# A change to a kernel

A Trainium2 kernel in Tile for eight cores. Each change is traced through the code before it is run; then its result is given, and at the end why.

## The inputs

From the reference program:

~~~python
kernel_name = 'mk_conv_preact_d1_conv_nhwc128_6d1b78'
_drawn_inputs = setup_float32
def setup_float32(seed: int = 0):
    np.random.seed(seed)
    _w = jnp.asarray
    def _rec_inputs():
        import jax
        import jax.numpy as jnp
        _gk = jax.random.key(0)
        x = -0.000125 + 0.9999 * jax.random.normal(jax.random.fold_in(_gk, 1), (16, 64, 256, 128), jnp.float32)
        return x
    x = _rec_inputs()
    def _L0_conv_setup():
        import jax, jax.numpy as jnp
        import numpy as np
        NUM_HEAD = 2
        key = jax.random.key(0)
        k1, k2, k3 = jax.random.split(key, 3)
        B, G, L, C = (16, 64, 256, 128)
        x = jax.random.normal(k1, (B, G, L, C), dtype=jnp.float32)
        W_qkv = jax.random.normal(k2, (3 * C, C), dtype=jnp.float32) * C ** (-0.5)
        b_qkv = jax.random.normal(k3, (3 * C,), dtype=jnp.float32) * 0.02
        return {'x': x, 'W_qkv': W_qkv, 'b_qkv': b_qkv}
    _L0_conv_all = _L0_conv_setup()
    _L0_conv_in = {k: v for k, v in _L0_conv_all.items() if k in ('W_qkv', 'b_qkv', )}
    del _L0_conv_all
    return {
        "x": x,
        "L0_conv_W_qkv": _L0_conv_in["W_qkv"],
        "L0_conv_b_qkv": _L0_conv_in["b_qkv"],
    }
def setup_float32(seed=0):
    import zlib
    import numpy as np
    out = dict(_drawn_inputs(seed))
    spreads = {}
    factors = {}
    for name, (base, spread) in spreads.items():
        noise = np.random.default_rng([zlib.crc32(name.encode()), seed]).standard_normal(out[name].shape)
        drawn = base * np.exp(spread * noise) if base else spread * noise
        out[name] = jnp.asarray(drawn.astype(out[name].dtype))
    for name, factor in factors.items():
        out[name] = (out[name] * factor).astype(out[name].dtype)
    return out
def setup_inputs():
    return {k: jnp.asarray(v).astype(jnp.bfloat16) for k, v in setup_float32(0).items()}
~~~

## The kernel

This version passes the check below.

~~~python
import concourse.bass as bass
import concourse.tile as tile
from concourse import mybir
from concourse.libnrt import PhysicalAddress, get_dma_mask_from_physical, logical_to_physical_core_id
from concourse.masks import make_identity
F32 = mybir.dt.float32
BF = mybir.dt.bfloat16
ALU = mybir.AluOpType
ACTF = mybir.ActivationFunctionType
AX = mybir.AxisListType
NC = 8
G8 = [list(range(NC))]
NBATCH = 16
GPC = 8
S = 6
K = 3
V_BUFS = 3
N_UNITS = NBATCH * GPC // 2
rounds = [(0, 1), (1, 2)] + [(u, u + 2) for u in range(2, N_UNITS - 2, 2)] + [(62, 63), (63, 64)]
round_of = {u: r for r, (lo, hi) in enumerate(rounds) for u in range(lo, hi)}
STAT_GROUPS = [[0], [1, 2], [3]] + [[b, b + 1] for b in range(4, NBATCH, 2)]
def input_shard_spec():
    return {}
def kernel(tc, ins, outs):
    nc = tc.nc
    x, W, bqkv = ins["x"], ins["L0_conv_W_qkv"], ins["L0_conv_b_qkv"]
    out = outs[0]
    B, G, L, C = x.shape
    scale = float(C) ** -0.5
    xv = x.rearrange("b g (p j) c -> b p g (j c)", j=2)
    ov = out.rearrange("b g (p j) c -> b p g (j c)", j=2)
    import contextlib
    with contextlib.ExitStack() as st:
        const = st.enter_context(tc.sbuf_pool(name="const", bufs=1))
        work = st.enter_context(tc.sbuf_pool(name="work", bufs=3))
        spool = st.enter_context(tc.sbuf_pool(name="spool", bufs=1))
        small = st.enter_context(tc.sbuf_pool(name="small", bufs=2))
        ps_s = st.enter_context(tc.psum_pool(name="ps_s", bufs=2))
        ps_o = st.enter_context(tc.psum_pool(name="ps_o", bufs=1))
        ps_a = st.enter_context(tc.psum_pool(name="ps_a", bufs=2))
        w_sb = const.tile([128, 3, 128], BF, name="w_sb")
        nc.scalar.dma_start(out=w_sb[:], in_=W.rearrange("(t d) c -> d t c", t=3))
        b_sb = const.tile([3, 128], BF, name="b_sb")
        nc.scalar.dma_start(out=b_sb[:], in_=bqkv.rearrange("(t d) -> t d", t=3))
        bv_row = const.tile([1, 128], BF, name="bv_row")
        nc.scalar.dma_start(out=bv_row[:], in_=bqkv[256:384].rearrange("(o d) -> o d", o=1))
        pid = nc.sync.snap(nc.sync.partition_id())
        g0 = nc.sync.snap(pid * GPC)
        xs = [const.tile([128, GPC, 256], BF, name=f"x{b}") for b in range(NBATCH)]
        for h in range(4):
            nc.sync.dma_start(out=xs[0][:, 2 * h:2 * h + 2, :], in_=xv[0][:, bass.ds(g0 + 2 * h, 2), :])
        is0 = nc.sync.snap(pid == 0)
        def load(b):
            nc.sync.dma_start(out=xs[b][:], in_=xv[b][:, bass.ds(g0, GPC), :])
        load(1)
        load(2)
        def gated_load(b):
            nc.vector.memset(xs[b][0:1, 0, 0:2], 0.0)
            load(b)
        warm = const.tile([128, 512], BF, name="warm")
        nc.vector.memset(warm[:], 0.0)
        ident = const.tile([128, 128], BF, name="ident")
        make_identity(nc, ident[:])
        identf = const.tile([128, 128], F32, name="identf")
        nc.vector.tensor_copy(identf[:], ident[:])
        blk = const.tile([128, 128], F32, name="blk")
        nc.vector.reduce_sum(
            blk[:, 0:32], ident[:].rearrange("p (g e) -> p g e", e=4), axis=AX.X)
        blk2 = const.tile([128, 32, 4], F32, name="blk2")
        nc.vector.tensor_copy(blk2[:], blk[:, 0:32].unsqueeze(2).to_broadcast([128, 32, 4]))
        n_el = float(4 * G * L)
        sel = const.tile([2 * NC, 2], F32, name="sel")
        nc.vector.reduce_sum(sel[:], identf[0:2 * NC, 0:2 * NC].rearrange("p (r t) -> p t r", t=2), axis=AX.X)
        nc.vector.tensor_scalar(sel[:], sel[:], 1.0 / n_el, None, op0=ALU.mult)
        ones_c = const.tile([128, 1], BF, name="ones_c")
        nc.vector.memset(ones_c[:], 1.0)
        ones_r = const.tile([1, 128], BF, name="ones_r")
        nc.vector.memset(ones_r[:], 1.0)
        mhalf = const.tile([128, 16], F32, name="mhalf")
        nc.gpsimd.memset(mhalf[:], -0.5)
        vbufs = []
        for i in range(V_BUFS):
            v = const.tile([128, 4, 2, 65], BF, name=f"v{i}")
            nc.gpsimd.memset(v[:, :, :, 64:65], 1.0)
            vbufs.append(v)
        wT = const.tile([128, 3, 128], BF, name="wT")
        bT = const.tile([128, 3], F32, name="bT")
        bv = const.tile([128, 128], F32, name="bv")
        def prepare_weights():
            pw = ps_a.tile([128, 1024], BF, name="pa", tag="pa")
            for t in range(3):
                nc.tensor.transpose(pw[:, t * 128:(t + 1) * 128], w_sb[:, t, :], ident[:])
            nc.vector.tensor_copy(wT[:].rearrange("p t d -> p (t d)"), pw[:, 0:384])
            pb = ps_a.tile([128, 1024], BF, name="pa", tag="pa")
            nc.tensor.transpose(pb[:, 0:3], b_sb[:], ident[0:3, 0:3])
            nc.vector.tensor_copy(bT[:], pb[:, 0:3])
            pbv = ps_a.tile([128, 512], F32, name="pa", tag="pa")
            nc.tensor.matmul(pbv[:, 0:128], lhsT=ones_r[:], rhs=bv_row[:], start=True, stop=True)
            nc.vector.tensor_copy(bv[:], pbv[:, 0:128])
        mv = const.tile([128, NBATCH, 2], F32, name="mv")
        acc = ps_o.tile([128, 2, 512], F32, name="acc")
        xt = acc[:].rearrange("p n f -> p (n f)").bitcast(BF).rearrange("p (n f) -> p n f", n=2)[:, :, 768:1024]
        SG = {}
        group_of = {b: gi for gi, bs in enumerate(STAT_GROUPS) for b in bs}
        def gram_pe(b):
            gm = ps_a.tile([128, 512], F32, name="pa", tag="pa")
            n = 2 * GPC
            for k in range(n):
                ch = xs[b][:, k // 2, (k % 2) * 128:(k % 2) * 128 + 128]
                nc.tensor.matmul(gm[:, 0:128], lhsT=ch, rhs=ch, start=(k == 0), stop=(k == n - 1), skip_group_check=True)
                nc.tensor.matmul(gm[:, 128:129], lhsT=ch, rhs=ones_c[:], start=False, stop=(k == n - 1), skip_group_check=True)
            SG["gm", b] = gm
        def gram_dve(b):
            gm = SG.pop(("gm", b))
            sm = small.tile([128, 2], F32, name="sm", bufs=4)
            dg = small.tile([128, 128], F32, name="dg")
            nc.vector.tensor_tensor(dg[:], gm[:, 0:128], identf[:], op=ALU.mult)
            nc.vector.tensor_copy(sm[:, 0:1], gm[:, 128:129])
            nc.vector.reduce_sum(sm[:, 1:2], dg[:], axis=AX.X)
            SG["sm", b] = sm
        def group_pe(b):
            pst = ps_a.tile([128, 512], F32, name="pa", tag="pa")
            nc.tensor.matmul(pst[0:2, 0:128], lhsT=SG.pop(("sm", b))[:], rhs=blk2[:].rearrange("p g e -> p (g e)"), start=True, stop=True)
            SG["pst", b] = pst
        def stat_tiles(gi):
            if ("mine", gi) not in SG:
                nb = len(STAT_GROUPS[gi])
                SG["mine", gi] = spool.tile([2, nb, 128], F32, name=f"mine{gi}", tag=f"mine{nb}", bufs=2)
                SG["every", gi] = spool.tile([2 * NC, nb, 128], F32, name=f"every{gi}", tag=f"every{nb}", bufs=2)
        def group_dve(b):
            gi = group_of[b]
            bs = STAT_GROUPS[gi]
            i = bs.index(b)
            stat_tiles(gi)
            nc.vector.tensor_copy(SG["mine", gi][:, i, :], SG.pop(("pst", b))[0:2, 0:128])
        def send_stats(gi):
            mine, every = SG["mine", gi], SG["every", gi]
            with tc.collective(replica_groups=G8, shared_outs=[every[:]], sems=1, stream="stat") as cc:
                inc = cc.remote_dma_broadcast_einops(
                    every[:].rearrange("p n f -> p (n f)"), mine[:].rearrange("p n f -> p (n f)"),
                    remote_sem=cc.sems[0], repeat="R p f -> S (R p) f")
                cc.wait_inc(cc.sems[0], inc, acquire=[every[:]])
        def stats_pe(gi):
            every, bs = SG["every", gi], STAT_GROUPS[gi]
            for i in range(len(bs)):
                nc.tensor.matmul(acc[:, 1, 330 + 2 * i:332 + 2 * i], lhsT=every[:, i, :], rhs=sel[:], start=True, stop=True)
        def stats_fin(gi):
            bs = STAT_GROUPS[gi]
            nb = len(bs)
            m = small.tile([128, nb, 2], F32, name="m", tag=f"m{nb}")
            nc.vector.tensor_copy(m[:].rearrange("p n t -> p (n t)"), acc[:, 1, 330:330 + 2 * nb])
            eng = nc.gpsimd
            var = small.tile([128, nb], F32, name="var", tag=f"var{nb}")
            eng.tensor_tensor(var[:], m[:, :, 0], m[:, :, 0], op=ALU.mult)
            eng.tensor_tensor(var[:], m[:, :, 1], var[:], op=ALU.subtract)
            eng.tensor_scalar(var[:], var[:], 0.0, 1e-5, op0=ALU.max, op1=ALU.add)
            eng.tensor_tensor(mv[:, bs[0]:bs[0] + nb, 1], var[:], mhalf[:, 0:nb], op=ALU.pow)
            eng.tensor_copy(mv[:, bs[0]:bs[0] + nb, 0], m[:, :, 0])
        def finish_stats(gi):
            stats_pe(gi)
            stats_fin(gi)
        rz_all = const.tile([128, N_UNITS, 8], F32, name="rz_all")
        T = {}
        def tr(u):
            if u >= N_UNITS:
                return
            b, p = u // 4, u % 4
            for i in range(4):
                nc.tensor.transpose(xt[:, i // 2, (i % 2) * 128:(i % 2) * 128 + 128], xs[b][:, 2 * p + i // 2, (i % 2) * 128:(i % 2) * 128 + 128], ident[:])
        def norm(u):
            if u >= N_UNITS:
                return
            b = u // 4
            xn = work.tile([128, 512], BF, name="xn", bufs=4)
            nc.vector.tensor_scalar(xn[:].rearrange("p (n f) -> p n f", n=2), xt, mv[:, b, 0:1], mv[:, b, 1:2], op0=ALU.subtract, op1=ALU.mult)
            T["xn", u] = xn
        def k_pe(u):
            if u >= N_UNITS:
                return
            pk = ps_a.tile([128, 512], F32, name="pa", tag="pa")
            nc.tensor.matmul(pk[:], lhsT=wT[:, 1, :], rhs=T["xn", u][:], start=True, stop=True)
            T["pk", u] = pk
        def q_pe(u):
            if u >= N_UNITS:
                return
            pq = ps_a.tile([128, 512], F32, name="pa", tag="pa")
            nc.tensor.matmul(pq[:], lhsT=wT[:, 0, :], rhs=T["xn", u][:], start=True, stop=True)
            T["pq", u] = pq
        def k_act(u):
            if u >= N_UNITS:
                return
            k = work.tile([128, 512], BF, name="k")
            nc.scalar.activation(k[:], T.pop(("pk", u))[:], ACTF.Identity, bias=bT[:, 1:2])
            T["k", u] = k
        def q_dve(u):
            if u >= N_UNITS:
                return
            q = work.tile([128, 512], BF, name="q")
            nc.vector.tensor_scalar(q[:], T.pop(("pq", u))[:], bT[:, 0:1], None, op0=ALU.add)
            T["q", u] = q
        def v_pe(u):
            if u >= N_UNITS:
                return
            xn = T.pop(("xn", u))
            pv = ps_a.tile([128, 512], F32, name="pa", tag="pa")
            for i in range(4):
                nc.tensor.matmul(pv[:, i * 128:(i + 1) * 128], lhsT=xn[:, i * 128:(i + 1) * 128], rhs=wT[:, 2, :], start=True, stop=True)
            T["pv", u] = pv
        def v_dve(u):
            if u >= N_UNITS:
                return
            v = vbufs[u % V_BUFS]
            nc.vector.tensor_tensor(
                v[:, :, :, 0:64], T.pop(("pv", u))[:].rearrange("p (i h c) -> p i h c", i=4, h=2),
                bv[:].rearrange("p (o h c) -> p o h c", o=1, h=2).to_broadcast([128, 4, 2, 64]), op=ALU.add)
        def score(u, n):
            if u >= N_UNITS:
                return
            q, k = T["q", u], T["k", u]
            s = ps_s.tile([128, 2, 2, 256], F32, name="s")
            for m in range(2):
                for h in range(2):
                    nc.tensor.matmul(
                        s[:, h, m, :], lhsT=k[h * 64:h * 64 + 64, n * 256 + m * 128:n * 256 + m * 128 + 128],
                        rhs=q[h * 64:h * 64 + 64, n * 256:n * 256 + 256], start=True, stop=True)
            T["s", u, n] = s
        def expo(u, n):
            if u >= N_UNITS:
                return
            p = work.tile([128, 2, 2, 256], BF, name="p", bufs=4)
            nc.scalar.activation(p[:], T.pop(("s", u, n))[:], ACTF.Exp, scale=scale)
            T["p", u, n] = p
        def attend(u, n):
            if not 0 <= u < N_UNITS:
                return
            p, v = T.pop(("p", u, n)), vbufs[u % V_BUFS]
            for j in range(2):
                for h in range(2):
                    g = j * 2 + h
                    for m in range(2):
                        nc.tensor.matmul(
                            acc[:, n, g * 65:g * 65 + 65], lhsT=p[:, h, m, j * 128:j * 128 + 128],
                            rhs=v[:, n * 2 + m, h, :], start=(m == 0), stop=(m == 1))
        ov4 = acc[:, :, 0:260].rearrange("p n (g e) -> p n g e", e=65)
        def rz_of(u):
            return rz_all[:, u, :].rearrange("p (n g o) -> p n g o", n=2, o=1)
        def recip(u):
            if 0 <= u < N_UNITS:
                nc.vector.reciprocal(rz_of(u), ov4[:, :, :, 64:65])
        def divide(u):
            if 0 <= u < N_UNITS:
                t = work.tile([128, 2, 4, 64], F32, name="t", bufs=4)
                nc.vector.tensor_tensor(t[:], ov4[:, :, :, 0:64], rz_of(u).to_broadcast([128, 2, 4, 64]), op=ALU.mult)
                T["t", u] = t
        def residual(u):
            if not 0 <= u < N_UNITS:
                return
            b, pr = u // 4, u % 4
            r = round_of[u]
            lo = rounds[r][0]
            if u == lo:
                T["ot", r] = work.tile([128, 1024], BF, name="ot", bufs=4)
            if u == N_UNITS - 1:
                check_range(len(CHUNKS) - 1)
                nc.vector.memset(T["ot", r][:, 513:514], 1.0)
                nc.vector.tensor_reduce(T["ot", r][:, 512:513], okc[:], axis=AX.X, op=ALU.min)
            o_t = T["ot", r]
            nc.gpsimd.tensor_tensor(
                o_t[:, (u - lo) * 512:(u - lo + 1) * 512], T.pop(("t", u))[:].rearrange("p n g c -> p (n g c)"),
                xs[b][:, 2 * pr:2 * pr + 2, :].rearrange("p n f -> p (n f)"), op=ALU.add)
            if u == rounds[r][1] - 1:
                send_round(r, T["ot", r])
        recv = [[const.tile([128, 1024], BF, name=f"recv{s}_{k}") for k in range(NC - 1)] for s in range(S)]
        last_recv = recv[(len(rounds) - 1) % S]
        for t in last_recv:
            nc.gpsimd.memset(t[:, 512:514], 1.0)
        CHUNKS = [(0, 32), (32, 56), (56, 64)]
        okc = const.tile([128, len(CHUNKS)], F32, name="okc")
        def check_range(i):
            lo, hi = CHUNKS[i]
            z = rz_all[:, lo:hi, :].rearrange("p u e -> p (u e)")
            n = (hi - lo) * 8
            ge = small.tile([128, 256], F32, name="ge", bufs=1)
            nc.vector.tensor_scalar(ge[:, 0:n], z, 1e-25, None, op0=ALU.is_ge)
            nc.vector.scalar_tensor_tensor(ge[:, 0:n], z, 1e25, ge[:, 0:n], op0=ALU.is_le, op1=ALU.mult)
            nc.vector.tensor_reduce(okc[:, i:i + 1], ge[:, 0:n], axis=AX.X, op=ALU.min)
        piggy = {}
        open_cc = []
        def open_rounds(c):
            rs_all = [r for r in range(c * K, min(c * K + K, len(rounds)))]
            gis = [piggy[r] for r in rs_all if r in piggy]
            for gi in gis:
                stat_tiles(gi)
            outs_ = [t[:] for r in rs_all for t in recv[r % S]] + [SG["every", gi][:] for gi in gis]
            cm = tc.collective(replica_groups=G8, shared_outs=outs_, sems=len(rs_all) + len(gis), stream=f"d{c % 2}", alternate_barrier_sems=True)
            cc = cm.__enter__()
            sem = {("r", r): cc.sems[i] for i, r in enumerate(rs_all)}
            sem.update({("s", gi): cc.sems[len(rs_all) + i] for i, gi in enumerate(gis)})
            open_cc.append((cm, cc, sem, outs_))
        def send_round(r, o_t):
            cm, cc, sem, outs_ = open_cc[-1]
            lo, hi = rounds[r]
            b, p0, w = lo // 4, lo % 4, (hi - lo) * 512
            rs = recv[r % S]
            gi = piggy.get(r)
            if gi is not None:
                mine, every = SG["mine", gi], SG["every", gi]
                inc = cc.remote_dma_broadcast_einops(
                    every[:].rearrange("p n f -> p (n f)"), mine[:].rearrange("p n f -> p (n f)"),
                    remote_sem=sem["s", gi], repeat="R p f -> S (R p) f")
                cc.wait_inc(sem["s", gi], inc, acquire=[every[:]])
            for arm in tc.SwitchCoreId([mybir.EngineType.Pool], n=128):
                rank = arm.logical % NC
                if rank == 0:
                    if r % K == 0:
                        cc.wait_entry_barrier(synchronizes=outs_)
                    n = 0
                    for lg in range(1, NC):
                        src = logical_to_physical_core_id(arm.logical + lg, 0, trn_type="TRN2")
                        n += bin(get_dma_mask_from_physical(src, arm.pa.phys)).count("1")
                    cc.wait_inc(sem["r", r], n, acquire=[t[:] for t in rs])
                else:
                    root = logical_to_physical_core_id(arm.logical - rank, 0, trn_type="TRN2")
                    mask = get_dma_mask_from_physical(arm.pa.phys, root)
                    sw = w + (2 if r == len(rounds) - 1 else 0)
                    cc.remote_dma(rs[rank - 1][:, 0:sw], o_t[:, 0:sw], remote_sem=sem["r", r],
                                  pid=PhysicalAddress.from_phys(root).pnc, routing_id=arm.pa.rid, dma_engine_mask=mask)
            if r % K == K - 1 or r == len(rounds) - 1:
                cm.__exit__(None, None, None)
                if r != len(rounds) - 1:
                    open_rounds(r // K + 1)
            ng = 2 * (hi - lo)
            step = min(ng, 4)
            for k in range(NC):
                src = (o_t if k == 0 else rs[k - 1])[:, 0:w].rearrange("p (n f) -> p n f", f=256)
                gs = k * GPC + 2 * p0
                for i in range(0, ng, step):
                    nc.sync.dma_start(out=ov[b][:, gs + i:gs + i + step, :], in_=src[:, i:i + step, :], cond=is0)
        ET = mybir.EngineType
        dve_todo, end_todo = {}, {}
        def at(todo, u, f, *args):
            todo.setdefault(u, []).append(lambda: f(*args))
        def plan(gi, units, at_unit, fin):
            (r,) = [i for i, (lo, hi) in enumerate(rounds) if hi == at_unit]
            piggy[r] = gi
            for b, u in zip(STAT_GROUPS[gi], units):
                at(end_todo, u, gram_pe, b)
                at(end_todo, u, gram_dve, b)
                at(end_todo, u + 1, group_pe, b)
                at(end_todo, u + 1, group_dve, b)
            at(end_todo, fin, stats_pe, gi)
            at(end_todo, fin, stats_fin, gi)
        plan(2, [1], 4, 7)
        plan(3, [3, 5], 8, 11)
        plan(4, [7, 11], 14, 18)
        plan(5, [15, 19], 24, 27)
        plan(6, [23, 27], 32, 35)
        plan(7, [31, 35], 40, 43)
        plan(8, [39, 43], 48, 51)
        at(dve_todo, 53, check_range, 0)
        at(dve_todo, 58, check_range, 1)
        loads = {u: u + 11 for u in range(NBATCH - 11)}
        def warm_up(n):
            wp = ps_s.tile([128, 2, 2, 256], F32, name="s")
            for _ in range(n):
                nc.tensor.matmul(wp[:, 0, :, :].rearrange("p m l -> p (m l)"), lhsT=warm[:, 0:128], rhs=warm[:], start=True, stop=True)
        with tc.manual_schedule(engines={ET.PE, ET.Activation, ET.DVE, ET.Pool}):
            warm_up(10)
            gram_pe(0)
            warm_up(2)
            gram_dve(0)
            group_pe(0)
            group_dve(0)
            send_stats(0)
            for b in range(3, 7):
                gated_load(b)
            prepare_weights()
            tr(0)
            gram_pe(1)
            gram_dve(1)
            warm_up(2)
            group_pe(1)
            group_dve(1)
            gram_pe(2)
            gram_dve(2)
            warm_up(2)
            group_pe(2)
            group_dve(2)
            warm_up(2)
            finish_stats(0)
            send_stats(1)
            warm_up(4)
            norm(0)
            for b in range(7, 11):
                gated_load(b)
            k_pe(0)
            q_pe(0)
            k_act(0)
            tr(1)
            q_dve(0)
            norm(1)
            score(0, 0)
            score(0, 1)
            tr(2)
            k_pe(1)
            q_pe(1)
            k_act(1)
            q_dve(1)
            norm(2)
            v_pe(0)
            v_dve(0)
            tr(3)
            q_pe(2)
            q_dve(2)
            norm(3)
            v_pe(1)
            v_dve(1)
            k_pe(2)
            open_rounds(0)
            for u in range(N_UNITS):
                if u == 1:
                    finish_stats(1)
                    norm(4)
                if u in loads:
                    gated_load(loads[u])
                expo(u, 0)
                expo(u, 1)
                k_act(u + 2)
                score(u + 1, 0)
                if u == 0:
                    attend(u, 0)
                    attend(u, 1)
                    recip(u)
                    divide(u)
                score(u + 1, 1)
                tr(u + 4)
                q_pe(u + 3)
                v_pe(u + 2)
                if u > 0:
                    norm(u + 4)
                q_dve(u + 3)
                if u > 0:
                    attend(u, 0)
                    attend(u, 1)
                    recip(u)
                    divide(u)
                v_dve(u + 2)
                for todo in (dve_todo, end_todo):
                    for f in todo.get(u, ()):
                        f()
                k_pe(u + 3)
                residual(u)
        fl = ps_a.tile([128, 512], F32, name="pa", tag="pa")
        flags = [T["ot", len(rounds) - 1]] + last_recv
        for i, t in enumerate(flags):
            nc.tensor.matmul(fl[0:1, 0:1], lhsT=t[:, 512:513], rhs=ones_c[:], start=(i == 0), stop=(i == NC - 1))
        bad = const.tile([1, 1], mybir.dt.int32, name="bad")
        nc.vector.tensor_scalar(bad[:], fl[0:1, 0:1], 128.0 * NC - 0.5, None, op0=ALU.is_lt)
        bad_reg = nc.values_load(bad[0:1, 0:1], min_val=0, max_val=1)
        with tc.If(bad_reg != 0):
            with tc.For_i(0, B, 1) as ib:
                mvb = small.tile([128, 1, 2], F32, name="mvb", bufs=1)
                nc.vector.tensor_copy(mvb[:], mv[:, bass.ds(ib, 1), :])
                with tc.For_i(0, G, 1) as ig:
                    safe_row(nc, work, small, ps_s, ps_a, xv, ov, ib, ig, mvb, ident, wT, bT, bv, scale)
def safe_row(nc, work, small, ps_s, ps_a, xv, ov, ib, ig, mvb, ident, wT, bT, bv, scale):
    xf = work.tile([128, 1, 1, 256], BF, name="sx", tag="k")
    nc.sync.dma_start(out=xf[:], in_=xv.rearrange("b p g f -> p b g f")[:, bass.ds(ib, 1), bass.ds(ig, 1), :])
    x = xf[:].rearrange("p b g f -> p (b g f)")
    px = ps_a.tile([128, 1024], BF, name="pa", tag="pa")
    for j in range(2):
        nc.tensor.transpose(px[:, j * 128:j * 128 + 128], x[:, j * 128:j * 128 + 128], ident[:])
    xn = work.tile([128, 256], BF, name="sxn", tag="xn", bufs=4)
    nc.vector.tensor_scalar(xn[:], px[:, 0:256], mvb[:, 0, 0:1], mvb[:, 0, 1:2], op0=ALU.subtract, op1=ALU.mult)
    qk = work.tile([128, 2, 256], BF, name="sqk", tag="q")
    pq = ps_a.tile([128, 512], F32, name="pa", tag="pa")
    for t in range(2):
        nc.tensor.matmul(pq[:, t * 256:t * 256 + 256], lhsT=wT[:, t, :], rhs=xn[:], start=True, stop=True)
        nc.vector.tensor_scalar(qk[:, t, :], pq[:, t * 256:t * 256 + 256], bT[:, t:t + 1], None, op0=ALU.add)
    v = work.tile([128, 2, 128], BF, name="sv", tag="ot", bufs=4)
    pv = ps_a.tile([128, 512], F32, name="pa", tag="pa")
    for j in range(2):
        nc.tensor.matmul(pv[:, j * 128:j * 128 + 128], lhsT=xn[:, j * 128:j * 128 + 128], rhs=wT[:, 2, :], start=True, stop=True)
        nc.vector.tensor_tensor(v[:, j, :], pv[:, j * 128:j * 128 + 128], bv[:], op=ALU.add)
    s = ps_s.tile([128, 4, 256], F32, name="s")
    for j in range(2):
        for h in range(2):
            hs = slice(h * 64, h * 64 + 64)
            nc.tensor.matmul(s[:, h * 2 + j, :], lhsT=qk[hs, 0, j * 128:j * 128 + 128], rhs=qk[hs, 1, :], start=True, stop=True)
    top = small.tile([128, 4], F32, name="stop", bufs=1)
    nc.vector.reduce_max(top[:], s[:], axis=AX.X)
    nc.vector.tensor_scalar(top[:], top[:], -scale, None, op0=ALU.mult)
    p = work.tile([128, 4, 256], BF, name="sp", tag="p", bufs=4)
    for e in range(4):
        nc.scalar.activation(p[:, e, :], s[:, e, :], ACTF.Exp, scale=scale, bias=top[:, e:e + 1])
    z = small.tile([128, 4], F32, name="sz", bufs=1)
    nc.vector.reduce_sum(z[:], p[:], axis=AX.X)
    nc.vector.reciprocal(z[:], z[:])
    pT = work.tile([128, 8, 128], BF, name="spT", tag="p", bufs=4)
    pp = ps_a.tile([128, 1024], BF, name="pa", tag="pa")
    for e in range(4):
        for m in range(2):
            nc.tensor.transpose(pp[:, (e * 2 + m) * 128:(e * 2 + m + 1) * 128], p[:, e, m * 128:m * 128 + 128], ident[:])
    nc.vector.tensor_copy(pT[:].rearrange("p e f -> p (e f)"), pp[:])
    po = ps_a.tile([128, 512], F32, name="pa", tag="pa")
    for e in range(4):
        for m in range(2):
            nc.tensor.matmul(po[:, (e % 2 * 2 + e // 2) * 64:(e % 2 * 2 + e // 2) * 64 + 64], lhsT=pT[:, e * 2 + m, :], rhs=v[:, m, (e // 2) * 64:(e // 2) * 64 + 64], start=(m == 0), stop=(m == 1))
    t = work.tile([128, 4, 64], F32, name="st", tag="t", bufs=4)
    nc.vector.tensor_tensor(
        t[:].rearrange("p (j h) c -> p j h c", h=2), po[:, 0:256].rearrange("p (j h c) -> p j h c", j=2, h=2),
        z[:].rearrange("p (h j o) -> p j h o", h=2, o=1).to_broadcast([128, 2, 2, 64]), op=ALU.mult)
    o = work.tile([128, 1, 1, 256], BF, name="so", tag="k")
    nc.vector.tensor_tensor(o[:].rearrange("p b g f -> p (b g f)"), t[:].rearrange("p e c -> p (e c)"), x, op=ALU.add)
    nc.sync.dma_start(out=ov.rearrange("b p g f -> p b g f")[:, bass.ds(ib, 1), bass.ds(ig, 1), :], in_=o[:])
~~~

## The check

Each version is built for the chip and then run in the instruction-level simulator with its race detector on. The run must end, and the outputs must be finite and agree with the reference within bounds. A version can fail by a data race, a semaphore race, a deadlock, NaN or inf, wrong values, a read of memory that it has not written, or a refusal by the build. The simulator fills memory that was never written with NaN and refuses most reads of bytes that still belong to an earlier tile. Tile gives a tile its slot at its first write; tiles of one tag take their slots in the order in which the code first writes them, while other ready work may be reordered; a deadlock over slots is found when the kernel is built. The race detector takes semaphore waits and drains, with what follows from them, as order. Queue order serves between TensorE's matmuls and transposes, except in the row-tile case below; on another engine it does not order a compute instruction's write after an earlier compute instruction's read, whatever the distance. It also counts as data races, when nothing orders them, two engines on one PSUM bank and 32-partition quadrant, reads included; two matmuls from different row tiles of one tiling mode into one bank and quadrant; and two Pool instructions in which different Q7 cores both read or both write the same 16 partitions, the cores being counted from each operand's start partition. A wait on an engine's compute instruction covers its earlier compute instructions. Most reads of SBUF or PSUM bytes last written under another tensor's name are refused, padding included.

## Change 1, to the kernel above

~~~diff
--- before.py
+++ after.py
@@ -161,18 +161,21 @@
             stats_fin(gi)
         rz_all = const.tile([128, N_UNITS, 8], F32, name="rz_all")
         T = {}
+        INS = {}
         def tr(u):
             if u >= N_UNITS:
                 return
             b, p = u // 4, u % 4
             for i in range(4):
-                nc.tensor.transpose(xt[:, i // 2, (i % 2) * 128:(i % 2) * 128 + 128], xs[b][:, 2 * p + i // 2, (i % 2) * 128:(i % 2) * 128 + 128], ident[:])
+                one = nc.tensor.transpose(xt[:, i // 2, (i % 2) * 128:(i % 2) * 128 + 128], xs[b][:, 2 * p + i // 2, (i % 2) * 128:(i % 2) * 128 + 128], ident[:])
+                for each in INS.get("od", ()):
+                    tc.declare_no_dep(one.ins, each.ins, reason="xt and the columns of O and Z are disjoint")
         def norm(u):
             if u >= N_UNITS:
                 return
             b = u // 4
             xn = work.tile([128, 512], BF, name="xn", bufs=4)
-            nc.vector.tensor_scalar(xn[:].rearrange("p (n f) -> p n f", n=2), xt, mv[:, b, 0:1], mv[:, b, 1:2], op0=ALU.subtract, op1=ALU.mult)
+            INS['norm'] = nc.vector.tensor_scalar(xn[:].rearrange("p (n f) -> p n f", n=2), xt, mv[:, b, 0:1], mv[:, b, 1:2], op0=ALU.subtract, op1=ALU.mult)
             T["xn", u] = xn
         def k_pe(u):
             if u >= N_UNITS:
@@ -238,19 +241,23 @@
                 for h in range(2):
                     g = j * 2 + h
                     for m in range(2):
-                        nc.tensor.matmul(
+                        one = nc.tensor.matmul(
                             acc[:, n, g * 65:g * 65 + 65], lhsT=p[:, h, m, j * 128:j * 128 + 128],
                             rhs=v[:, n * 2 + m, h, :], start=(m == 0), stop=(m == 1))
+                        tc.declare_no_dep(one.ins, INS["norm"].ins, reason="xt and the columns of O and Z are disjoint")
+                        for each in INS.get("od", ()):
+                            tc.add_manual_dep(one.ins, each.ins.name, mybir.DependencyInfo(
+                                mybir.DependencyClass.Sync, mybir.DependencyReason.DATA), reason="O and Z were read")
         ov4 = acc[:, :, 0:260].rearrange("p n (g e) -> p n g e", e=65)
         def rz_of(u):
             return rz_all[:, u, :].rearrange("p (n g o) -> p n g o", n=2, o=1)
         def recip(u):
             if 0 <= u < N_UNITS:
-                nc.vector.reciprocal(rz_of(u), ov4[:, :, :, 64:65])
+                INS['r'] = nc.vector.reciprocal(rz_of(u), ov4[:, :, :, 64:65])
         def divide(u):
             if 0 <= u < N_UNITS:
                 t = work.tile([128, 2, 4, 64], F32, name="t", bufs=4)
-                nc.vector.tensor_tensor(t[:], ov4[:, :, :, 0:64], rz_of(u).to_broadcast([128, 2, 4, 64]), op=ALU.mult)
+                INS['od'] = (INS['r'], nc.vector.tensor_tensor(t[:], ov4[:, :, :, 0:64], rz_of(u).to_broadcast([128, 2, 4, 64]), op=ALU.mult))
                 T["t", u] = t
         def residual(u):
             if not 0 <= u < N_UNITS:
@@ -443,8 +450,10 @@
                     attend(u, 0)
                     attend(u, 1)
                     recip(u)
+                    v_dve(u + 2)
                     divide(u)
-                v_dve(u + 2)
+                else:
+                    v_dve(u + 2)
                 for todo in (dve_todo, end_todo):
                     for f in todo.get(u, ()):
                         f()
~~~

### Trace

1. The diff, hunk by hunk.
 - Hunk 1: adds `INS`. Each of the four transposes in `tr` (writing `xt`, both banks of `acc`) calls `declare_no_dep` against both members of `INS["od"]`. `norm` stores its instruction.
 - Hunk 2: each of the sixteen matmuls of a unit's two `attend` calls (`acc[:, n, 0:260]`) calls `declare_no_dep` against the last `norm`, and `add_manual_dep` with class Sync on the last `od`. `recip` and `divide` store their instructions.
 - Hunk 3: for u > 0, `v_dve(u + 2)` moves ahead of `divide(u)`. For u = 0 the order is unchanged.
 - No pool tag, tile shape, slot count or hardware semaphore changes in the text.

2. Layout of `acc`. It is `[128, 2, 512]` F32, that is 2 × 2048 bytes per partition, so n = 0 is one bank and n = 1 the next. O and Z take F32 columns 0 to 259 of each bank. `xt` views the bytes as BF, with `[:, :, 768:1024]`, which is F32 columns 384 to 511 of each bank. The statistics use columns 330 to 333 of bank 1. The columns are disjoint, as the reason string says. The banks are not: `xt`, O and Z share both banks and all four quadrants.

3. Does disjointness of columns suffice? The Trainium skill's PSUM page says that TensorE writing and VectorE reading one bank and quadrant at once collide whether or not they touch the same bytes, and that the hardware does not arbitrate. The check also counts two engines on one bank and quadrant as a data race. Each pair whose edge was removed therefore needs an order from elsewhere. The pairs are `tr` against `recip`/`divide`, and `attend` against `norm`.

4. First trips, pair `attend`/`norm`. Before the loop the order is `norm(2)`, `v_pe(0)`, `v_dve(0)`, `tr(3)`, `q_pe(2)`, `q_dve(2)`, `norm(3)`, `v_pe(1)`, `v_dve(1)`, `k_pe(2)`. In trip 0 come `expo(0, 0)`, `expo(0, 1)`, `k_act(2)`, `score(1, 0)`, `attend(0, 0)`. At that `attend`, `INS["norm"]` is `norm(3)`, which reads both banks on VectorE. `INS` has no "od", so no manual edge is added.
 Does TensorE wait on `norm(3)`, or on a later VectorE instruction, before `attend(0, 0)`?
 - `v_pe(1)` takes the `ps_a` slot of `v_pe(0)`, freed by `v_dve(0)`, ahead of `norm(3)`. It reads `xn(1)`, older still.
 - `k_pe(2)` takes the slot of `q_pe(2)`, freed by `q_dve(2)`, also ahead of `norm(3)`. It reads `xn(2)`.
 - `score(1, 0)` reads `q(1)` and `k(1)`, and its `s` slot is freed by `expo(0, 0)` on ScalarE.
 - `attend(0, 0)` reads `vbufs[0]`, written by `v_dve(0)`, and `p(0, 0)`.
 - The ScalarE work before it, `expo(0, 0)`, depends on scores of unit 0, whose `q` is older than `norm(3)`.
 None of these reaches `norm(3)`. Its TensorE write and VectorE read of one bank are unordered. In the other direction, `norm(3)` waits only for `tr(3)`, which is ahead of `attend(0, 0)`.

5. Trip 0, pair `tr`/`divide`. `recip(0)` and `divide(0)` set "od"; then `score(1, 1)` and `tr(4)` follow on TensorE. `tr(4)` keeps its own edge to `norm(3)`, which is earlier than `recip(0)` on VectorE, so a wait for it covers nothing later. `score(1, 1)` needs `expo(0, 1)` for its slot. Neither names `divide(0)`. The transposes write columns 384 to 511 of both banks while `recip(0)` and `divide(0)` may read columns 0 to 259 of those banks. Unordered again.

6. A middle trip, u = 10. The VectorE order is `norm(14)`, `q_dve(13)`, `recip(10)`, `v_dve(12)`, `divide(10)`. On TensorE: `tr(14)`, `q_pe(13)`, `v_pe(12)`, `attend(10, ·)`, any planned work (none at u = 10), `k_pe(13)`, then in trip 11 `score(12, 0)`, `score(12, 1)`, `tr(15)`.
 - `k_pe(13)` reuses the slot of `q_pe(13)`, freed by `q_dve(13)`, before `recip(10)`.
 - `score(12, ·)` takes `s` slots freed by `expo(11, ·)` and reads `q(12)`, made in trip 9.
 - `tr(15)` needs `norm(14)`, before `recip(10)`.
 - `q_pe(14)`, the first instruction that needs `v_dve(12)`, comes after `tr(15)`, and even that is ahead of `divide(10)`.
 So `tr(15)` is not held for `divide(10)`. Could ScalarE carry the order? `expo(11, ·)` waits for scores and for `p` slots freed by `attend(9, ·)`; `k_act(13)` waits for `k_pe(13)`. None waits on `divide(10)`. The overlap stands.

7. Same trip, `attend(10, 0)` against `norm(14)`. The manual edges give `recip(9)` and `divide(9)`, both earlier on VectorE than `norm(14)`. `q_pe(13)` needs `v_dve(11)` from trip 9. `v_pe(12)` takes the slot of `k_pe(12)`, freed by `k_act(12)`. `p(10, ·)` comes from ScalarE. Nothing makes TensorE wait for `norm(14)`, so the second pair also recurs in steady state.

8. Last trips. For u ≥ 60, `tr(u + 4)` and `norm(u + 4)` return early; `INS["norm"]` stays `norm(63)`, and `attend(59, ·)` is the last matmul group that can overlap it freshly. No new fault appears in the tail. The statistics matmuls carry no `declare_no_dep`, so their edges stay.

9. The manual edges themselves. Do they close a cycle? `attend(u)` waits on `divide(u - 1)`, which precedes it in code and needs `attend(u - 1)`, `recip(u - 1)` and the slot of `t`, besides what is ahead of it on VectorE, all earlier in code. No cycle. They do protect O and Z from being overwritten before `divide` reads them.

10. The moved `v_dve(u + 2)`. It writes `vbufs[(u + 2) % 3]`, last read by `attend(u - 1, ·)`, which precedes it; `attend(u, ·)` reads slot u % 3, a different one. Its input `pv` was produced before `attend(u)`. For u = 10 it writes slot 0, last read by `attend(9)`, while `attend(10)` reads slot 1. This closes. `divide` still follows `recip`, with Tile placing the wait for `rz_all`.

11. Values and names. `xt` and O/Z do not share bytes, and all reads have their writers under the name `acc`. "norm" is set before the first `attend`, and `INS.get("od", ())` covers the early `tr` calls. Whether the builder rejects such a declaration is not in the printed lines; nothing printed points to a refusal.

12. Weighing. The data flow by bytes holds, and no slot cycle appears. The removed edges were what kept TensorE and VectorE apart on the two shared banks. `attend(0, 0)` against `norm(3)` comes first in code, `tr(4)` against `recip(0)`/`divide(0)` next, and both recur through most trips. The forecast is a data race reported as a PSUM bank conflict on `acc`.

Verdict before the run: it fails with a data race (chance of passing: 5 in 100).

### Result

The version failed with a data race.

~~~text
concourse.bass_interp.WorkerRaceCondition: Worker process crashed during simulation: 1 (exit code 1), 2 (exit code 1), 3 (exit code 1), 4 (exit code 1), 5 (exit code 1), 6 (exit code 1), 7 (exit code 1), 8 (exit code 1)
Worker 1 raised bass_rust.PsumBankConflict: PSUM bank conflict (core 0): PE WRITE(acc_177) and the earlier DVE READ(acc_177) both use PSUM bank 4, partitions 0-31, and nothing orders them: the earlier instruction is DVE instruction #40 and engine PE is only synchronized with DVE instructions through #39. Two engines may not access one 2048-byte PSUM bank within the same 32-partition quadrant at the same time, reads included and whether or not their bytes overlap (here partitions 0-127 on DVE and 0-127 on PE): the bank is one single-ported RAM per partition and the hardware does not arbitrate.  [cut]
Prior Instruction I-490 : DVE TensorScalarPtr out=[dt.bfloat16@xn_489_set:[[512, 128], [1, 512]]] in=[dt.bfloat16@acc_177_set+768:[[2048, 128], [1024, 2], [1, 256]], dt.float32@mv_176_set:[[32, 128], [1, 1]], dt.float32@mv_176_set+1:[[32, 128], [1, 1]]] op0=AluOpType.subtract reverse0=False op1=AluOpType.mult reverse1=False apply_transpose=False is_tensor_scalar_addr=False is_scalar_tensor_tensor=False is_tensor_tensor_scan=False negate_second_output=False  update:S[DVE_88]++1 layer=timed_kernel
Current Instruction I-518 :  PE Matmult out=[dt.float32@acc_177_set:[[1024, 128], [1, 65]]] in=[dt.bfloat16@v0_167_set:[[520, 128], [1, 65]], dt.bfloat16@p_507_set:[[1024, 128], [1, 128]]] start_tensor_calc=True stop_tensor_calc=False tile_size=(128, 128) tile_position=(0, 0) ldweights=False  layer=timed_kernel
Prior Instruction Traceback:
File "kernel.py", line 422, i
~~~

## Why change 1 failed

Another version passed the same check. Against the failing version:

~~~diff
--- before.py
+++ after.py
@@ -161,21 +161,18 @@
             stats_fin(gi)
         rz_all = const.tile([128, N_UNITS, 8], F32, name="rz_all")
         T = {}
-        INS = {}
         def tr(u):
             if u >= N_UNITS:
                 return
             b, p = u // 4, u % 4
             for i in range(4):
-                one = nc.tensor.transpose(xt[:, i // 2, (i % 2) * 128:(i % 2) * 128 + 128], xs[b][:, 2 * p + i // 2, (i % 2) * 128:(i % 2) * 128 + 128], ident[:])
-                for each in INS.get("od", ()):
-                    tc.declare_no_dep(one.ins, each.ins, reason="xt and the columns of O and Z are disjoint")
+                nc.tensor.transpose(xt[:, i // 2, (i % 2) * 128:(i % 2) * 128 + 128], xs[b][:, 2 * p + i // 2, (i % 2) * 128:(i % 2) * 128 + 128], ident[:])
         def norm(u):
             if u >= N_UNITS:
                 return
             b = u // 4
             xn = work.tile([128, 512], BF, name="xn", bufs=4)
-            INS['norm'] = nc.vector.tensor_scalar(xn[:].rearrange("p (n f) -> p n f", n=2), xt, mv[:, b, 0:1], mv[:, b, 1:2], op0=ALU.subtract, op1=ALU.mult)
+            nc.vector.tensor_scalar(xn[:].rearrange("p (n f) -> p n f", n=2), xt, mv[:, b, 0:1], mv[:, b, 1:2], op0=ALU.subtract, op1=ALU.mult)
             T["xn", u] = xn
         def k_pe(u):
             if u >= N_UNITS:
@@ -241,23 +238,19 @@
                 for h in range(2):
                     g = j * 2 + h
                     for m in range(2):
-                        one = nc.tensor.matmul(
+                        nc.tensor.matmul(
                             acc[:, n, g * 65:g * 65 + 65], lhsT=p[:, h, m, j * 128:j * 128 + 128],
                             rhs=v[:, n * 2 + m, h, :], start=(m == 0), stop=(m == 1))
-                        tc.declare_no_dep(one.ins, INS["norm"].ins, reason="xt and the columns of O and Z are disjoint")
-                        for each in INS.get("od", ()):
-                            tc.add_manual_dep(one.ins, each.ins.name, mybir.DependencyInfo(
-                                mybir.DependencyClass.Sync, mybir.DependencyReason.DATA), reason="O and Z were read")
         ov4 = acc[:, :, 0:260].rearrange("p n (g e) -> p n g e", e=65)
         def rz_of(u):
             return rz_all[:, u, :].rearrange("p (n g o) -> p n g o", n=2, o=1)
         def recip(u):
             if 0 <= u < N_UNITS:
-                INS['r'] = nc.vector.reciprocal(rz_of(u), ov4[:, :, :, 64:65])
+                nc.vector.reciprocal(rz_of(u), ov4[:, :, :, 64:65])
         def divide(u):
             if 0 <= u < N_UNITS:
                 t = work.tile([128, 2, 4, 64], F32, name="t", bufs=4)
-                INS['od'] = (INS['r'], nc.vector.tensor_tensor(t[:], ov4[:, :, :, 0:64], rz_of(u).to_broadcast([128, 2, 4, 64]), op=ALU.mult))
+                nc.vector.tensor_tensor(t[:], ov4[:, :, :, 0:64], rz_of(u).to_broadcast([128, 2, 4, 64]), op=ALU.mult)
                 T["t", u] = t
         def residual(u):
             if not 0 <= u < N_UNITS:
@@ -440,20 +433,17 @@
                     recip(u)
                     divide(u)
                 score(u + 1, 1)
-                tr(u + 4)
                 q_pe(u + 3)
                 v_pe(u + 2)
-                if u > 0:
-                    norm(u + 4)
                 q_dve(u + 3)
+                v_dve(u + 2)
+                tr(u + 4)
                 if u > 0:
                     attend(u, 0)
                     attend(u, 1)
                     recip(u)
-                    v_dve(u + 2)
+                    norm(u + 4)
                     divide(u)
-                else:
-                    v_dve(u + 2)
                 for todo in (dve_todo, end_todo):
                     for f in todo.get(u, ()):
                         f()
~~~

The rule comes from the message and the PSUM skill page: two engines may not use one bank and 32-partition quadrant at once, whether or not their bytes overlap. `xt` (F32 columns 384 to 511) and O/Z (0 to 259) are disjoint columns of the same two banks of `acc`.

The line `tc.declare_no_dep(one.ins, INS["norm"].ins, ...)` removed the edge from `norm` to the `attend` matmuls. In the message I-490, DVE instruction #40, is a `TensorScalarPtr` reading `acc` at +768 with `mv` operands: a `norm`. I-518 is the matmul with `v0` and `p`, writing `acc` columns 0 to 64: the first matmul of `attend(0, 0)`. The `norm` is `norm(3)`, which `INS["norm"]` holds at that call: counted in the code's order, with none for `make_identity`, it is the 40th VectorE instruction, and `q_dve(2)` is the 39th. PE was synchronized with DVE only through #39, one short. The added manual edges name only `recip` and `divide`, and at u = 0 `INS` holds no "od".

In the passing kernel Tile's own same-bank dependency protected the pair. The repair's second hunk deletes this `declare_no_dep`, and its first deletes the one in `tr`; that restores the edges and is a cure. The new order in the third hunk is not what removes the fault.

A chip has this hazard too: the page measures collisions as `PSUM_COLLISION`, status 1004, with mostly wrong data for the reader.

The trace in hindsight. Step 4 decided it: it found `attend(0, 0)` unordered after `norm(3)`, the pair reported, by showing that no wait reached past `q_dve(2)`.

Step 6 holds on a recount: `loads` has keys 0 to 4 only, so no `gated_load` adds to the VectorE order at u = 10.

Step 8 holds as well: `INS["norm"]` is `norm(63)` for `attend(60, ·)` to `attend(63, ·)` too, but their manual edges wait for `recip` and `divide` instructions that follow `norm(63)` on VectorE.

The `tr` against `recip`/`divide` pair is not in the printed message. The repair drops its `declare_no_dep` too, so the passing version lacks it. Step 11's doubt about a build refusal is settled: simulation began.

To carry over. When a change declares no dependency between a TensorE write and a VectorE read of one PSUM tile because their columns are disjoint, check whether they share a bank and quadrant, and whether another wait still orders that pair.
